# A change to a kernel

A Trainium2 kernel in raw Bass. Each change is traced through the code before it is run; then its result is given, and at the end why.

## The inputs

From the reference program:

~~~python
kernel_name = 'mk_decoder_preln_d1_seqx_r4_d495e4'
~~~

The reference program's inputs, by name, type and shape:

~~~text
x: float32 [2, 1024, 256]
ctx_1024: float32 [2, 154, 256]
fside_Bx16xSxS2_0: float32 [2, 16, 1024, 154]
mask_Bx16xSxS2_bk1: bool [2, 16, 1024, 154]
L0_attn_w_qkv: float32 [256, 768]
L0_attn_w_out: float32 [512, 256]
L0_attn_alpha: float32 [16]
L0_attn_beta: float32 [16]
L0_xattn_Wq: float32 [256, 1024]
L0_xattn_bq: float32 [1024]
L0_xattn_Wk: float32 [256, 1024]
L0_xattn_bk: float32 [1024]
L0_xattn_Wv: float32 [256, 1024]
L0_xattn_bv: float32 [1024]
L0_xattn_Wo: float32 [1024, 256]
L0_xattn_bo: float32 [256]
L0_ffn_gate_w: float32 [8, 256]
L0_ffn_gate_b: float32 [8]
L0_ffn_w1: float32 [8, 256, 352]
L0_ffn_b1: float32 [8, 352]
L0_ffn_w3: float32 [8, 256, 352]
L0_ffn_b3: float32 [8, 352]
L0_ffn_w2: float32 [8, 352, 256]
L0_ffn_b2: float32 [8, 256]
L0_ffn_sw1: float32 [256, 352]
L0_ffn_sb1: float32 [352]
L0_ffn_sw3: float32 [256, 352]
L0_ffn_sb3: float32 [352]
L0_ffn_sw2: float32 [352, 256]
L0_ffn_sb2: float32 [256]
~~~

## The kernel

This version passes the check below. Parts that the changes do not touch are left out, as marked.

~~~python
from collections import namedtuple
from contextlib import ExitStack
import numpy as np
import concourse.bass as bass
from concourse import mybir
ALU = mybir.AluOpType
ACT = mybir.ActivationFunctionType
AX = mybir.AxisListType
F32 = mybir.dt.float32
U8 = mybir.dt.uint8
I32 = mybir.dt.int32
U32 = mybir.dt.uint32
P = 128
B = 2
S = 1024
D = 256
N = B * S
NT = N // P
NCH = 4
CT = 512
H = 16
SK = 154
SP = 160
PW = 2 * SK
NE = 8
F = 352
MT = [(0, 128), (128, 128), (256, 96)]
BIG = 3.0e38
RG = 17 * P
NF = 2 * N // P
MIXED = (18, 22, 26, 30)
NX = len(MIXED)
NS = NF + NX
FULL = [s for s in range(NS) if s not in MIXED]
ADD = [s + sum(m < s for m in MIXED) for s in range(NS)]
LAST = [a + (s in MIXED) for s, a in enumerate(ADD)]
XW = D + 2
NA = 16
XROWS = NE * RG + 2 * NX * P
ZROWS = N + NE * P + 2 * NX * P
NU = NT // 2
NR = 8
class Signal:
    def __init__(self, sem, events):
        self.sem = sem
        self.at = {event: n + 1 for n, event in enumerate(events)}
        self.count = 0
    def __getitem__(self, event):
        return self.at[event]
    def next(self, event):
        self.count += 1
        assert self.at[event] == self.count, (event, self.count)
        return self.sem, 1
class Steps:
    def __init__(self, sem):
        self.sem = sem
        self.count = 0
    def next(self):
        self.count += 1
        return self.sem, 1
class Waits:
    def __init__(self, engine):
        self.engine = engine
        self.past = {}
    def wait_ge(self, sem, n):
        if n > self.past.get(id(sem), 0):
            self.engine.wait_ge(sem, n)
            self.past[id(sem)] = n
Use = namedtuple("Use", "i e empty filled drained")
class Banks:
    def __init__(self):
        self.turn = 0
        self.fills = [0] * 8
        self.drains = [0] * 8
        self.given = [(i, 0) for i in range(8)]
        self.use = {}
    def fill(self, key, i, back):
        e, empty = self.given[i]
        self.fills[i] += 1
        self.given[i] = (back, self.drains[back])
        self.use[key] = Use(i, e, empty, self.fills[i], self.drains[back])
        return self.use[key]
    def take(self, key, drains=1):
        i = self.turn % 8
        self.turn += 1
        self.drains[i] += drains
        return self.fill(key, i, i)
    def take_pair(self, key):
        if self.turn % 8 == 7:
            self.turn += 1
        i = self.turn % 8
        self.turn += 2
        self.drains[i] += 1
        return self.fill((*key, 0), i, i), self.fill((*key, 1), i + 1, i)
    def __getitem__(self, key):
        return self.use[key]
NORMS = [(1, 0), (1, 1), (1, 2), (1, 3), (2, 0), (2, 1), (2, 2), (3, 0), (2, 3), (3, 1), (3, 2), (3, 3)]
SLOT = {kc: i % 3 for i, kc in enumerate(NORMS)}
BETWEEN = {2: (2, 2), 3: (3, 0), 4: (2, 3), 5: (3, 1), 7: (3, 2)}
FILL = {3: (0, 0), 4: (0, 1), 5: (1, 0), 6: (1, 1)}
CONTENTS = [(0,), (1,), ()]
TRIOS = [(0, 3), (3, 6), (6, 8)]
ORDER = [2 * j + r for lo, hi in TRIOS for r in range(2) for j in range(lo, hi)]
CROSSED = [ORDER[i ^ (i // 4 % 2)] for i in range(H)]
PHI = [("k", 0), ("k", 1), ("q", 0), ("q", 1)]
SPLIT = [(1, 0), (3, 3)]
SHARED = [(c, half) for c in range(NCH) for half in range(2)]
def rows_read(s):
    return 16 * sum(1 + 2 * (r in MIXED) for r in range(s % NR, s + 1, NR))
def heads_of(t):
    return [(0, 8), (8, H)] if t in (0, 14) else [(0, H)]
def rows(v, n):
    return v.rearrange("(a n) -> a n", a=1).broadcast_to([P, n])
def per_token(v):
    return v.rearrange("p (t a) -> p t a", a=1).broadcast_to([P, 4, NE])
def per_expert(v):
    return v.rearrange("p (a n) -> p a n", a=1).broadcast_to([P, 4, NE])
def by_slot(v, n):
    return v.rearrange("p (s a) -> p s a", a=1).broadcast_to([P, n, NE])
def by_end(v, n):
    return v.rearrange("p (a n) -> p a n", a=1).broadcast_to([P, n, NE])
def decoder(nc, A, xs, out):
    with ExitStack() as ctx:
        def sb(name, shape, dt=F32):
            return ctx.enter_context(nc.sbuf_tensor(name, shape, dt))
        def sem(name):
            return ctx.enter_context(nc.semaphore(name))
        def signal(name, events):
            return Signal(sem(name), events)
        pb = ctx.enter_context(nc.psum_tensor("pb", [P, 8, 512], F32))
        full = [sem(f"full{i}") for i in range(8)]
        free = [sem(f"free{i}") for i in range(8)]
        bank = Banks()
# ... lines 134 to 137 left out
        xn = sb("xn", [P, 2, 4, XW])
        xnT = sb("xnT", [P, 3, 2, CT])
        st = sb("st", [P, 4, 6])
        mv = sb("mv", [P, 2, 4, 2])
# ... lines 142 to 192 left out
        KV = sb("KV", [P, NE * 960])
# ... lines 194 to 230 left out
        runs = [R1[:, a:a + 4096].rearrange("p (w j n) -> p w j n", w=2, j=4) for a in (3072, 8192)]
        tmps = [R1[:, 7168:8192], R2[:, 1024:2048]]
        den = R3[:, 5632:5632 + P]
        qT = R1[:, 0:2048].rearrange("p (j n) -> p j n", j=8)
# ... lines 235 to 242 left out
        xnf = xn[:, :, :, :].rearrange("p b i n -> p (b i n)")
        xnTf = xnT[:, :, :, :].rearrange("p r k n -> p (r k n)")
        wqf = wq[:, :, :].rearrange("p k n -> p (k n)")
        wof = wo[:, :, :].rearrange("p j n -> p (j n)")
# ... lines 247 to 276 left out
        helped = signal("helped", SPLIT)
        decay = signal("decay", ["add", "recip", "max"])
        decexp = signal("decexp", [0])
        phi = signal("phi", [(c, *p) for c in range(NCH) for p in PHI])
# ... lines 281 to 307 left out
        def added(a):
            return 16 * (a // 2 + 1)
        def spent(kc):
            k, c = kc
            return bank[("pj", c, "q", 1) if k == 1 else ("q", 2 * c + 1, 7) if k == 2 else ("sm", c, 1, 2)]
        block = ctx.enter_context(nc.Block())
        @block.tensor
        def _(e):
            w = Waits(e)
            def turned(k, c):
                for h in range(2):
                    u = bank.take(("xnT", k, c, h))
                    w.wait_ge(in_id, 32)
                    w.wait_ge(normed.sem, normed[k, c])
                    if (k, c) in SPLIT:
                        w.wait_ge(helped.sem, helped[k, c])
                    w.wait_ge(free[u.e], u.empty)
                    b2 = NORMS.index((k, c)) % 2
                    for i in range(4):
                        ins = e.transpose(pb[:, u.i, i * P:(i + 1) * P], xn[:, b2, i, h * P:(h + 1) * P], ident[:, :])
                    ins.then_inc(full[u.i], 1)
            def await_xnT(k, c):
                for h in range(2):
                    u = bank["xnT", k, c, h]
                    w.wait_ge(free[u.i], u.drained)
            def keys(lo, hi):
                for j in range(lo, hi):
                    u = bank.take(("key", j))
                    w.wait_ge(in_ctx, 16)
                    w.wait_ge(in_wk[j // 4], 16)
                    w.wait_ge(free[u.e], u.empty)
                    for k in range(2):
                        ins = e.matmul(pb[:, u.i, 0:PW], wk[:, k, j * P:(j + 1) * P], ctxT[:, k, :, 0:SK],
                                       start=(k == 0), stop=(k == 1))
                    ins.then_inc(full[u.i], 1)
            def contents(b):
                w.wait_ge(in_ctx, 16)
                w.wait_ge(in_wv, 16)
                for n in range(2):
                    u = bank.take(("con", b, n))
                    w.wait_ge(free[u.e], u.empty)
                    for k in range(2):
                        ins = e.matmul(pb[:, u.i, :], ctxT[:, k, b, 0:P], wv[:, k, 512 * n:512 * n + 512],
                                       start=(k == 0), stop=(k == 1))
                    ins.then_inc(full[u.i], 1)
                u = bank.take(("con", b, 2))
                w.wait_ge(free[u.e], u.empty)
                for k in range(2):
                    for r in range(4):
                        ins = e.matmul(pb[32 * r:32 * r + 32, u.i, 0:256], ctxT[:, k, b, P:SP],
                                       wv[:, k, :].rearrange("p (g r n) -> p g r n", g=4, r=4)[:, :, r, :],
                                       start=(k == 0), stop=(k == 1))
                ins.then_inc(full[u.i], 1)
            def project(c, name, blk, col):
                r = SLOT[1, c]
                u = bank.take(("pj", c, name, blk))
                await_xnT(1, c)
                w.wait_ge(in_wqkv, 16)
                w.wait_ge(free[u.e], u.empty)
                for k in range(2):
                    ins = e.matmul(pb[:, u.i, :], wqkv[:, k, col * P:(col + 1) * P], xnT[:, r, k, :],
                                   start=(k == 0), stop=(k == 1))
                ins.then_inc(full[u.i], 1)
            def scan_rest(c):
                project(c, "kv", 0, 4)
                project(c, "k", 1, 3)
                project(c, "kv", 1, 5)
                for blk in range(2):
                    project(c, "q", blk, blk)
            def densum(c):
                u = bank.take(("den", c))
                w.wait_ge(in_cst, 48)
                w.wait_ge(free[u.e], u.empty)
                for j in range(4):
                    w.wait_ge(qks.sem, qks[c, j // 2])
                    for t in range(4):
                        ins = e.matmul(pb[32 * t:32 * t + 32, u.i, 0:P], sel[:, j, :],
                                       runs[c % 2][:, 0, j, t * P:(t + 1) * P], start=(j == 0), stop=(j == 3))
                ins.then_inc(full[u.i], 1)
            def divided(c):
                quarters = [bank.take(("div", c, t)) for t in range(4)]
                w.wait_ge(dened.sem, dened[c])
                for u in quarters:
                    w.wait_ge(free[u.e], u.empty)
                for j in range(4):
                    for t, u in enumerate(quarters):
                        ins = e.matmul(pb[:, u.i, j * P:(j + 1) * P], selT[32 * t:32 * t + 32, j, :],
                                       den[32 * t:32 * t + 32, :], start=True, stop=True)
                        if j == 3:
                            ins.then_inc(full[u.i], 1)
            def mixed(c, between=None):
                w.wait_ge(in_wout, 16)
                for h in range(2):
                    if h and between is not None:
                        turned(*between)
                    u = bank.take(("mix", c, h))
                    w.wait_ge(free[u.e], u.empty)
                    for t in (2 * h, 2 * h + 1):
                        d = bank["div", c, t]
                        w.wait_ge(free[d.i], d.drained)
                        for j in range(4):
                            ins = e.matmul(pb[:, u.i, t % 2 * D:t % 2 * D + D],
                                           runs[c % 2][:, 1, j, t * P:(t + 1) * P], wout[:, j, :],
                                           start=(j == 0), stop=(j == 3))
                    ins.then_inc(full[u.i], 1)
            def queries(u8, js=range(8)):
                c = u8 // 2
                r, cols = SLOT[2, c], slice(u8 % 2 * 256, u8 % 2 * 256 + 256)
                await_xnT(2, c)
                w.wait_ge(in_wq, 16)
                for j in js:
                    u = bank.take(("q", u8, j))
                    w.wait_ge(free[u.e], u.empty)
                    for k in range(2):
                        ins = e.matmul(pb[:, u.i, 0:256], wq[:, k, j * P:(j + 1) * P], xnT[:, r, k, cols],
                                       start=(k == 0), stop=(k == 1))
                    ins.then_inc(full[u.i], 1)
# ... lines 425 to 442 left out
            def gate(c):
                r = SLOT[3, c]
                u = bank.take(("gate", c))
                await_xnT(3, c)
                w.wait_ge(in_sm, 224)
                w.wait_ge(free[u.e], u.empty)
                for k in range(2):
                    for i in range(4):
                        ins = e.matmul(pb[32 * i:32 * i + 32, u.i, 0:P], gw[:, k, :], xnT[:, r, k, i * P:(i + 1) * P],
                                       start=(k == 0), stop=(k == 1))
                ins.then_inc(full[u.i], 1)
            def gate_turned(c):
                u = bank.take(("gateT", c))
                d = bank["gate", c]
                w.wait_ge(free[d.i], d.drained)
                w.wait_ge(free[u.e], u.empty)
                e.transpose(pb[:, u.i, 0:P], gl[:, :], ident[:, :]).then_inc(full[u.i], 1)
            def weights_turned(u8, hf, k):
                u = bank.take(("pT", u8, hf, k))
                w.wait_ge(free[u.e], u.empty)
                for i in range(2):
                    n = 2 * k + i
                    lo = P * (8 * hf + n) if n < 8 else 2048 + P * (2 * hf + n - 8)
                    for q in range(2):
                        w.wait_ge(scaled.sem, scaled[2 * u8 + q, hf])
                        ins = e.transpose(pb[:, u.i, (2 * i + q) * P:(2 * i + q + 1) * P], wts[q][:, lo:lo + P],
                                          ident[:, :])
                ins.then_inc(full[u.i], 1)
# ... lines 471 to 473 left out
                def turned_in(n):
                    d = bank["pT", u8, hf, n // 2]
                    w.wait_ge(free[d.i], d.drained)
                    return pT[:, hf, n, :]
# ... lines 478 to 506 left out
            def combined(u8):
                w.wait_ge(in_wo, 32)
                for q in range(2):
                    u = bank.take(("wo", u8, q))
                    w.wait_ge(free[u.e], u.empty)
                    for j in range(8):
                        d = bank["av", u8, j // 4, j // 2 % 2, 0]
                        w.wait_ge(free[d.i], d.drained)
                        ins = e.matmul(pb[:, u.i, 0:D], oT[:, j, q * P:(q + 1) * P], wo[:, j, :],
                                       start=(j == 0), stop=(j == 7))
                    ins.then_inc(full[u.i], 1)
            def combined_by_halves(u8):
                tiles = [bank.take(("wo", u8, q)) for q in range(2)]
                for hf in range(2):
                    for q, u in enumerate(tiles):
                        w.wait_ge(free[u.e], u.empty)
                        for j in range(4 * hf, 4 * hf + 4):
                            d = bank["av", u8, hf, j // 2 % 2, 0]
                            w.wait_ge(free[d.i], d.drained)
                            ins = e.matmul(pb[:, u.i, 0:D], oT[:, j, q * P:(q + 1) * P], wo[:, j, :],
                                           start=(j == 0), stop=(j == 7))
                        if hf:
                            ins.then_inc(full[u.i], 1)
            def place(c):
                u = bank.take(("place", c))
                gt2 = gt[:, :, :].rearrange("p t n -> p (t n)")
                w.wait_ge(zeroed.sem, zeroed["ones"])
                w.wait_ge(gated.sem, gated[c])
                w.wait_ge(free[u.e], u.empty)
                e.matmul(pb[:, u.i, 0:32], tri, gt2, start=True, stop=True)
                e.matmul(pb[:, u.i, 32:64], ones[:, :], gt2, start=True, stop=True).then_inc(full[u.i], 1)
            def shared_mm(c, half, third=None, amid=None):
                r, cols = SLOT[3, c], slice(half * 256, half * 256 + 256)
                await_xnT(3, c)
                w.wait_ge(in_sm, 224)
                for m, (lo, mw) in enumerate(MT):
                    u = bank.take(("sm", c, half, m))
                    w.wait_ge(free[u.e], u.empty)
                    for q, wm in enumerate((sw1, sw3)):
                        for k in range(2):
                            ins = e.matmul(pb[0:mw, u.i, q * 256:q * 256 + 256], wm[:, k, lo:lo + mw],
                                           xnT[:, r, k, cols], start=(k == 0), stop=(k == 1))
                    ins.then_inc(full[u.i], 1)
                    if m == third:
                        amid()
            def shared_out(c, half, amid=None):
                for i in range(2):
                    u = bank.take(("so", c, half, i))
                    w.wait_ge(free[u.e], u.empty)
                    for m, (lo, mw) in enumerate(MT):
                        w.wait_ge(hZs.sem, hZs[c, half, m])
                        ins = e.matmul(pb[:, u.i, 0:D], hZof[2 * c + half][0:mw, m, i * P:(i + 1) * P],
                                       sw2[0:mw, m, :], start=(m == 0), stop=(m == 2))
                    ins.then_inc(full[u.i], 1)
                    if i == 0 and amid is not None:
                        amid()
            def idle_products():
                w.wait_ge(zeroed.sem, zeroed["ones"])
                for _ in range(16):
                    e.matmul(pb[:, 7, 0:P], ones[:, :], ones[:, :], start=True, stop=True)
# ... lines 567 to 626 left out
            def expert(s):
                if s in MIXED:
                    return
                f = FULL.index(s)
                w.wait_ge(slots.sem, slots["early" if f < NA else "late"])
                w_reg[s] = e.value_load(sei[0:1, 0, f:f + 1], min_val=0, max_val=NE - 1)
            def rows_turned(s):
                u = bank.take(("xsT", s))
                w.wait_ge(in_row[s % NR], rows_read(s))
                w.wait_ge(free[u.e], u.empty)
                for k in range(2):
                    ins = e.transpose(pb[:, u.i, k * P:(k + 1) * P], xsl[:, s % NR, k * P:(k + 1) * P], ident[:, :])
                ins.then_inc(full[u.i], 1)
            def hidden(s):
                d = bank["xsT", s]
                w.wait_ge(free[d.i], d.drained)
                w.wait_ge(in_ew, 304)
                for q in range(2):
                    u = bank.take(("hid", s, q))
                    w.wait_ge(free[u.e], u.empty)
                    for k in range(2):
                        ins = e.matmul(pb[:, u.i, 0:F], xsT[:, s % 2, k, :],
                                       ew13[:, bass.ds(w_reg[s] * 1408 + q * 704 + k * F, F)],
                                       start=(k == 0), stop=(k == 1))
                    ins.then_inc(full[u.i], 1)
            def hidden_mixed(s):
# ... lines 653 to 656 left out
                for q in range(2):
                    u = bank.take(("hid", s, q))
                    w.wait_ge(free[u.e], u.empty)
                    for k in range(2):
# ... lines 661 to 664 left out
            def hidden_turned(s):
                u = bank.take(("hT", s))
                w.wait_ge(hsilu.sem, hsilu[s])
                w.wait_ge(free[u.e], u.empty)
                for m, (lo, mw) in enumerate(MT):
                    ins = e.transpose(pb[0:mw, u.i, m * P:(m + 1) * P], sZ[:, s % 2, lo:lo + mw], ident[:, :])
                ins.then_inc(full[u.i], 1)
            def results(s):
                u = bank.take(("y", s))
                d = bank["hT", s]
                w.wait_ge(free[d.i], d.drained)
                w.wait_ge(in_ew2, 256)
                w.wait_ge(free[u.e], u.empty)
                for m, (lo, mw) in enumerate(MT):
                    ins = e.matmul(pb[:, u.i, 0:D], sT[0:mw, s % 2, m, :],
                                   ew2[0:mw, bass.ds(w_reg[s] * 768 + m * D, D)], start=(m == 0), stop=(m == 2))
                ins.then_inc(full[u.i], 1)
            def results_mixed(s):
                g = MIXED.index(s) % 2
                u = bank.take(("y", s))
                d = bank["hT", s]
                w.wait_ge(free[d.i], d.drained)
                w.wait_ge(free[u.e], u.empty)
                for m, (lo, mw) in enumerate(MT):
                    for h in range(2):
                        ins = e.matmul(pb[64 * h:64 * h + 64, u.i, 0:D], sT[0:mw, s % 2, m, 64 * h:64 * h + 64],
                                       mw2[g][h][0:mw, m, :], start=(m == 0), stop=(m == 2))
                ins.then_inc(full[u.i], 1)
            rows_turned(0)
            shared_out(3, 0)
            for s in range(NS + 2):
                if s + 1 < NS:
                    rows_turned(s + 1)
                if s == 0:
                    expert(0)
                if s in MIXED:
                    hidden_mixed(s)
                elif s < NS:
                    hidden(s)
                if s + 1 < NS:
                    expert(s + 1)
                if s == 0:
                    shared_out(3, 1)
                if s == NS:
                    results(s - 2)
                if 1 <= s <= NS:
                    hidden_turned(s - 1)
                if s - 2 in MIXED:
                    results_mixed(s - 2)
                elif s >= 2 and s != NS:
                    results(s - 2)
        @block.scalar
        def _(e):
            w = Waits(e)
            def turned(k, c):
                r = SLOT[k, c]
                n = NORMS.index((k, c))
                if n >= 3:
                    d = spent(NORMS[n - 3])
                    w.wait_ge(full[d.i], d.filled)
                for h in range(1 if n == 0 else 2):
                    u = bank["xnT", k, c, h]
                    w.wait_ge(full[u.i], u.filled)
                    e.copy(xnT[:, r, h, :], pb[:, u.i, :]).then_inc(free[u.i], 1)
            def normalise(k, c):
                n = NORMS.index((k, c))
                if n >= 2:
                    d = bank[("xnT", *NORMS[n - 2], 1)]
                    w.wait_ge(full[d.i], d.filled)
                    w.wait_ge(to_xs, 128 * sum(kc[0] == 3 for kc in NORMS[:n - 1]))
                w.wait_ge(rooted.sem, rooted[(k, c), 3])
                for i in range(2 if (k, c) in SPLIT else 4):
                    ins = e.activation(xn[:, n % 2, i, 0:D], x[:, 4 * c + i, :], ACT.Identity,
                                       bias=nm[:, n % 2, i:i + 1], scale=rs[:, n % 2, i:i + 1])
                ins.then_inc(*normed.next((k, c)))
            def keys(lo, hi):
                w.wait_ge(in_bqk, 16)
                for j in range(lo, hi):
                    u = bank["key", j]
                    w.wait_ge(full[u.i], u.filled)
                    e.activation(kT[:, :, j, :], pb[:, u.i, 0:PW].rearrange("p (b k) -> p b k", b=B), ACT.Identity,
                                 bias=bqk[:, 1, j:j + 1]).then_inc(free[u.i], 1)
            def contents(b):
                for n in range(2):
                    u = bank["con", b, n]
                    w.wait_ge(full[u.i], u.filled)
                    e.copy(vm[b][:, 8 * n:8 * n + 8, :], pb[:, u.i, :].rearrange("p (h n) -> p h n", h=8)
                           ).then_inc(free[u.i], 1)
                u = bank["con", b, 2]
                w.wait_ge(full[u.i], u.filled)
                e.copy(vr[b], pb[:, u.i, 0:256].rearrange("p (g n) -> p g n", g=4)).then_inc(free[u.i], 1)
            def scan(c, kinds):
                for name, blk in kinds:
                    u = bank["pj", c, name, blk]
                    w.wait_ge(full[u.i], u.filled)
                    if c or name == "q":
                        w.wait_ge(phi.sem, phi[c, name, blk] - 2)
                    tmp = tmps[blk]
                    e.activation(tmp[:, 0:512], pb[:, u.i, :], ACT.Exp)
                    e.activation(tmp[:, 512:1024], pb[:, u.i, :], ACT.Relu).then_inc(free[u.i], 1)
            def queries(u8, js=range(8)):
                w.wait_ge(bq.sem, bq[0])
                if u8 == 1:
                    w.wait_ge(qks.sem, qks[3, 1])
                    w.wait_ge(qkv.sem, qkv[3, 1])
                    w.wait_ge(run.sem, run[3, 1, 3])
                if u8 > 1:
                    for t in (2 * u8 - 2, 2 * u8 - 1):
                        for r in range(2):
                            d = bank["s", t, 2, r]
                            w.wait_ge(full[d.i], d.filled)
                for j in js:
                    u = bank["q", u8, j]
                    w.wait_ge(full[u.i], u.filled)
                    e.activation(qTs[u8][:, j, :], pb[:, u.i, 0:256], ACT.Identity, bias=bq8[:, j:j + 1],
                                 scale=0.125).then_inc(free[u.i], 1)
            def exps(t, heads):
                a4 = t % 4
                for hs in heads_of(t):
                    if hs[0] <= heads[0] < hs[1]:
                        w.wait_ge(topped.sem, topped[t, hs, 2])
                for h in heads:
                    ins = e.activation(att[t % 3][:, h, :], att[t % 3][:, h, :], ACT.Exp,
                                       bias=mx[:, a4, 1, h:h + 1], accum_out=mx[:, a4, 2, h:h + 1])
                    if h == H - 1:
                        ins.then_inc(*raised.next(t))
            def evacuate(u8, hf, lo, hi):
                for i in range(4 if u8 else 0):
                    d = bank["av", u8 - 1, hf, i // 2, i % 2]
                    w.wait_ge(full[d.i], d.filled)
                for k in range(lo, hi):
                    u = bank["pT", u8, hf, k]
                    w.wait_ge(full[u.i], u.filled)
                    e.copy(pT[:, hf, 2 * k:2 * k + 2, :], pb[:, u.i, :].rearrange("p (i q) -> p i q", i=2)).then_inc(free[u.i], 1)
            def gate(c):
                d = bank["gateT", c]
                w.wait_ge(free[d.i], d.drained)
                e.activation(lg[:, :, :], lg[:, :, :], ACT.Exp).then_inc(*gatexp.next(c))
            def shared_silu(c, half):
                for m, (lo, mw) in enumerate(MT):
                    u = bank["sm", c, half, m]
                    w.wait_ge(free[u.i], u.drained)
                    z = hZof[2 * c + half][0:mw, m, :]
                    e.activation(z, z, ACT.Silu).then_inc(*hZs.next((c, half, m)))
            def shared_first(c, half):
                n = 2 * c + half
                for m, (lo, mw) in enumerate(MT):
                    u = bank["sm", c, half, m]
                    if n:
                        d = bank["sm", (n - 1) // 2, (n - 1) % 2, m]
                        w.wait_ge(free[d.i], d.drained)
                    w.wait_ge(full[u.i], u.filled)
                    e.activation(hA[m][0:mw, :], pb[0:mw, u.i, 0:256], ACT.Identity,
                                 bias=b13[0:mw, 0, m:m + 1]).then_inc(*hAs.next((c, half, m)))
# ... lines 819 to 828 left out
            w.wait_ge(in_cst, 48)
            e.activation(dec2[:, :, :], dec[:, :, :], ACT.Exp, scale=-1.0).then_inc(*decexp.next(0))
            scan(0, PHI[0:1])
            normalise(1, 1)
# ... lines 833 to 894 left out
            def rows_turned(s):
                u = bank["xsT", s]
                if s >= 2:
                    d = bank["hid", s - 2, 1]
                    w.wait_ge(full[d.i], d.filled)
                w.wait_ge(full[u.i], u.filled)
                e.copy(xsT[:, s % 2, :, :], pb[:, u.i, 0:256].rearrange("p (k q) -> p k q", k=2)).then_inc(free[u.i], 1)
            def silu(s):
                w.wait_ge(hmul.sem, hmul[s])
                e.activation(sZ[:, s % 2, :], sZ[:, s % 2, :], ACT.Silu).then_inc(*hsilu.next(s))
            def hidden_turned(s):
                u = bank["hT", s]
                if s >= 2:
                    d = bank["y", s - 2]
                    w.wait_ge(full[d.i], d.filled)
                w.wait_ge(full[u.i], u.filled)
                e.copy(sT[:, s % 2, 0:2, :], pb[:, u.i, 0:256].rearrange("p (m q) -> p m q", m=2))
                e.copy(sT[0:96, s % 2, 2, :], pb[0:96, u.i, 256:384]).then_inc(free[u.i], 1)
# ... lines 913 to 948 left out
        def _(e):
            w = Waits(e)
            def stats(k, c, lo=0, hi=4):
                n = NORMS.index((k, c))
                if k == 1:
                    w.wait_ge(in_x[c], 32 if c == 0 else 16)
                else:
                    d = bank[("mix", c, (hi - 1) // 2) if k == 2 else ("wo", 2 * c + (hi - 1) // 2, (hi - 1) % 2)]
                    w.wait_ge(free[d.i], d.drained)
                if n >= 2:
                    w.wait_ge(rooted.sem, rooted[NORMS[n - 2], 3])
                for i in range(lo, hi):
                    t = 4 * c + i
                    e.bn_stats(st[:, i, :], x[:, t, :]).then_inc(*stat.next(((k, c), i, 0)))
                    w.wait_ge(stat.sem, stat[(k, c), i, 0])
                    e.bn_aggr(mv[:, n % 2, i, :], st[:, i, :]).then_inc(*stat.next(((k, c), i, 1)))
            def normalise(k, c):
                n = NORMS.index((k, c))
                if n >= 2:
                    d = bank[("xnT", *NORMS[n - 2], 1)]
                    w.wait_ge(full[d.i], d.filled)
                    w.wait_ge(to_xs, 128 * sum(kc[0] == 3 for kc in NORMS[:n - 1]))
                w.wait_ge(rooted.sem, rooted[(k, c), 3])
                for i in (2, 3):
                    ins = e.tensor_scalar(xn[:, n % 2, i, 0:D], x[:, 4 * c + i, :], rs[:, n % 2, i:i + 1],
                                          nm[:, n % 2, i:i + 1], ALU.mult, ALU.add)
                ins.then_inc(*helped.next((k, c)))
            def decays():
                w.wait_ge(decexp.sem, decexp[0])
                e.tensor_scalar(dec2[:, :, :], dec2[:, :, :], 1.0, None, ALU.add).then_inc(*decay.next("add"))
                w.wait_ge(decay.sem, decay["add"])
                e.reciprocal(dec2[:, :, :], dec2[:, :, :]).then_inc(*decay.next("recip"))
                w.wait_ge(decay.sem, decay["recip"])
                e.tensor_scalar(dec2[:, :, :], dec2[:, :, :], 1e-8, None, ALU.max).then_inc(*decay.next("max"))
            def keys():
                w.wait_ge(in_bqk, 16)
                e.tensor_scalar(bq8[:, :], bqk[:, 0, :], 0.125, None, ALU.mult).then_inc(*bq.next(0))
            def phi_of(c, name, blk):
                u = bank["pj", c, name, blk]
                w.wait_ge(free[u.i], u.drained)
                tmp = tmps[blk]
                e.scalar_tensor_tensor(out=(kb if name == "k" else qb)[:, blk, :], in0=tmp[:, 0:512], scalar=1.0,
                                       in1=tmp[:, 512:1024], op0=ALU.min, op1=ALU.add).then_inc(*phi.next((c, name, blk)))
            def times_value(c, blk):
                u = bank["pj", c, "kv", blk]
                w.wait_ge(full[u.i], u.filled)
                w.wait_ge(phi.sem, phi[c, "k", blk])
                e.tensor_tensor(kvb[:, blk, :], pb[:, u.i, :], kb[:, blk, :], ALU.mult).then_inc(free[u.i], 1)
            def running(c, v, blk):
                w.wait_ge(decay.sem, decay["max"])
                if c >= 2:
                    d = bank["mix", c - 2, 1]
# ... lines 1001 to 1004 left out
                if v:
                    d = bank["pj", c, "kv", blk]
                    w.wait_ge(free[d.i], d.drained)
                for f in range(2):
# ... lines 1009 to 1012 left out
            def scan(c):
                if c:
                    w.wait_ge(qkv.sem, qkv[c - 1, 1])
                for blk in range(2):
                    phi_of(c, "k", blk)
                    running(c, 0, blk)
                    times_value(c, blk)
                    running(c, 1, blk)
                w.wait_ge(run.sem, run[c, 1, 3])
                if c % 2 == 0:
                    e.tensor_copy(carry[:, :, 0:4], runs[c % 2][:, :, :, CT - 1]).then_inc(*carried.next(c))
            def products(c, v):
                w.wait_ge(phi.sem, phi[c, "q", 1])
                w.wait_ge(run.sem, run[c, 1, 3])
                if c % 2 == 0:
                    w.wait_ge(carried.sem, carried[c])
                for f in range(2):
                    r = runs[c % 2][:, v, 2 * f:2 * f + 2, :]
                    e.tensor_tensor(r, r, qb, ALU.mult).then_inc(*(qkv if v else qks).next((c, f)))
            def densum(c):
                u = bank["den", c]
                w.wait_ge(full[u.i], u.filled)
                if c:
                    for t in range(4):
                        d = bank["div", c - 1, t]
                        w.wait_ge(full[d.i], d.filled)
                e.tensor_scalar(den, pb[:, u.i, 0:P], 1e-6, None, ALU.max).then_inc(free[u.i], 1)
                w.wait_ge(free[u.i], u.drained)
                e.reciprocal(den, den).then_inc(*dened.next(c))
            def divided(c):
                w.wait_ge(qkv.sem, qkv[c, 1])
                for t in range(4):
                    u = bank["div", c, t]
                    r = runs[c % 2][:, 1, :, t * P:(t + 1) * P]
                    w.wait_ge(full[u.i], u.filled)
                    e.tensor_tensor(r, pb[:, u.i, :].rearrange("p (j n) -> p j n", j=4), r, ALU.mult
                                    ).then_inc(free[u.i], 1)
            def mixed(c):
                for h in range(2):
                    u = bank["mix", c, h]
                    t = 4 * c + 2 * h
                    w.wait_ge(full[u.i], u.filled)
                    e.tensor_tensor(x[:, t:t + 2, :], pb[:, u.i, :].rearrange("p (t n) -> p t n", t=2), x[:, t:t + 2, :],
                                    ALU.add).then_inc(free[u.i], 1)
# ... lines 1057 to 1076 left out
            def mask(t, hs):
                s, (lo, hi) = t % 2, hs
                d = bank["s", t, 2, 0]
                w.wait_ge(in_mk[s], 16 * (t // 2 + 1))
                w.wait_ge(free[d.i], d.drained)
                e.scalar_tensor_tensor(out=att[t % 3][:, lo:hi, :], in0=mk[:, s, lo:hi, :], scalar=-BIG,
                                       in1=att[t % 3][:, lo:hi, :], op0=ALU.mult, op1=ALU.add
                                       ).then_inc(*masked.next((t, hs)))
            def top(t, hs):
                a4, (lo, hi) = t % 4, hs
                w.wait_ge(masked.sem, masked[t, hs])
                e.tensor_reduce(mx[:, a4, 0, lo:hi], att[t % 3][:, lo:hi, :], AX.X, ALU.max
                                ).then_inc(*topped.next((t, hs, 0)))
                w.wait_ge(topped.sem, topped[t, hs, 0])
# ... lines 1091 to 1096 left out
            def total(t):
                w.wait_ge(raised.sem, raised[t])
                e.reciprocal(mx[:, t % 4, 3, :], mx[:, t % 4, 2, :]).then_inc(*summed.next(t))
# ... lines 1100 to 1112 left out
            def attended(u8, qs=(0, 1)):
                w.wait_ge(xbo.sem, xbo[u8])
                for q in qs:
                    u = bank["wo", u8, q]
                    t = 2 * u8 + q
                    w.wait_ge(full[u.i], u.filled)
                    e.tensor_tensor(x[:, t, :], pb[:, u.i, 0:D], x[:, t, :], ALU.add).then_inc(free[u.i], 1)
            def step(op, *args, **kw):
                w.wait_ge(chain.sem, chain.count)
                op(*args, **kw).then_inc(*chain.next())
            def logits(c):
                u = bank["gate", c]
                w.wait_ge(full[u.i], u.filled)
                e.tensor_copy(gl[:, :], pb[:, u.i, 0:P]).then_inc(free[u.i], 1)
            def gate(c, amid=None):
# ... lines 1128 to 1132 left out
                w.wait_ge(full[u.i], u.filled)
                step(e.tensor_reduce, gm[:, :], lg4, AX.X, ALU.max)
                w.wait_ge(chain.sem, chain.count)
                e.tensor_tensor(lg[:, :, :], lg4, per_token(gm[:, :]), ALU.subtract).then_inc(free[u.i], 1)
# ... lines 1137 to 1143 left out
                for i, ox in enumerate((o1, o2)):
                    o = ox[:, 4 * c:4 * c + 4, :]
                    step(e.tensor_reduce, gm[:, :], ga[:, :, :], AX.X, ALU.max)
                    step(e.tensor_tensor, gt[:, :, :], ga[:, :, :], per_token(gm[:, :]), ALU.is_ge)
                    step(e.tensor_tensor, gt[:, :, :], gt[:, :, :], per_expert(iot[:, :]), ALU.mult)
                    step(e.tensor_reduce, gm[:, :], gt[:, :, :], AX.X, ALU.max)
                    step(e.tensor_tensor, o, per_expert(iot[:, :]), per_token(gm[:, :]), ALU.is_equal)
                    step(e.tensor_tensor, gt[:, :, :], o, lg[:, :, :], ALU.mult)
# ... lines 1152 to 1173 left out
                step(e.tensor_tensor, ga[:, :, :], ga[:, :, :], per_expert(eoff[:, :]), ALU.add)
                for i, ox in enumerate((o1, o2)):
                    step(e.tensor_tensor, gt[:, :, :], ga[:, :, :], ox[:, 4 * c:4 * c + 4, :], ALU.mult)
                    step(e.tensor_reduce, posf[:, i, :], gt[:, :, :], AX.X, ALU.add)
                w.wait_ge(chain.sem, chain.count)
                e.tensor_copy(pos[:, c, :, :], posf[:, :, :]).then_inc(*placed.next(c))
            def await_hZ(n):
                if n == 5:
                    d = bank["q", 7, 7]
                else:
                    r = n - 2 if n > 5 else n - 1
                    d = bank["so", r // 2, r % 2, 1]
                w.wait_ge(full[d.i], d.filled)
            def shared_act(c, half):
                n = 2 * c + half
                if n:
                    await_hZ(n)
                for m, (lo, mw) in enumerate(MT):
                    u = bank["sm", c, half, m]
                    w.wait_ge(hAs.sem, hAs[c, half, m])
                    e.scalar_tensor_tensor(out=hZof[n][0:mw, m, :], in0=pb[0:mw, u.i, 256:512],
                                           scalar=b13[0:mw, 1, m:m + 1], in1=hA[m][0:mw, :], op0=ALU.add, op1=ALU.mult
                                           ).then_inc(free[u.i], 1)
            def shared_held(c, half):
                n = 2 * c + half
                await_hZ(n)
                for m, (lo, mw) in enumerate(MT):
                    u = bank["sm", c, half, m]
                    d = bank["sm", (n - 1) // 2, (n - 1) % 2, m]
                    w.wait_ge(free[d.i], d.drained)
                    w.wait_ge(full[u.i], u.filled)
                    e.tensor_scalar(hA[m][0:mw, :], pb[0:mw, u.i, 0:256], b13[0:mw, 0, m:m + 1], None, ALU.add
                                    ).then_inc(*hBs.next((half, m)))
                    w.wait_ge(hBs.sem, hBs[half, m])
                    e.scalar_tensor_tensor(out=hZof[n][0:mw, m, :], in0=pb[0:mw, u.i, 256:512],
                                           scalar=b13[0:mw, 1, m:m + 1], in1=hA[m][0:mw, :], op0=ALU.add, op1=ALU.mult
                                           ).then_inc(free[u.i], 1)
            def shared_out(c, half):
                w.wait_ge(xsb.sem, xsb[c])
                for i in range(2):
                    t = 4 * c + 2 * half + i
                    u = bank["so", c, half, i]
                    w.wait_ge(full[u.i], u.filled)
                    e.tensor_tensor(x[:, t, :], pb[:, u.i, 0:D], x[:, t, :], ALU.add).then_inc(free[u.i], 1)
            stats(1, 0)
            normalise(1, 0)
            u = bank["xnT", 1, 0, 1]
            w.wait_ge(full[u.i], u.filled)
            e.tensor_copy(xnT[:, SLOT[1, 0], 1, :], pb[:, u.i, :]).then_inc(free[u.i], 1)
            stats(1, 1)
            decays()
            keys()
            for c in range(NCH):
                scan(c)
                for blk in range(2):
                    phi_of(c, "q", blk)
                if c:
                    mixed(c - 1)
                products(c, 0)
                if c < 2:
                    stats(1, c + 2)
                else:
                    stats(2, c - 2)
                densum(c)
                products(c, 1)
                divided(c)
            scores(0)
            scores(1)
            for t in range(2):
                for hs in heads_of(t):
                    mask(t, hs)
                    top(t, hs)
            total(0)
            mixed(3)
            def amid_gate():
                total(15)
                attended(6)
                shared_held(2, 1)
            for u8 in range(1, NU):
                t0, t1 = 2 * u8, 2 * u8 + 1
                gating = (u8 - 3) // 2 if u8 >= 3 and u8 % 2 else None
                if u8 == 7:
                    stats(3, 2, 2, 4)
                scores(t0)
                if u8 > 1:
                    total(t0 - 1)
                    scores(t1)
                else:
                    stats(2, 2, 0, 2)
                    scores(t1, range(0, 2))
                    total(1)
                    scores(t1, range(2, 3))
                    stats(2, 2, 2, 4)
                if u8 == 4:
                    stats(2, 3)
                if gating is not None and u8 < 7:
                    stats(3, gating, 2, 4)
                if u8 == 7:
                    shared_out(*FILL[6])
# ... lines 1273 to 1341 left out
            def late_ends():
                w.wait_ge(prows.sem, prows[0])
                step(e.tensor_scalar, ntf[:, :], n_e, 63.0, None, ALU.add)
                step(e.tensor_copy, nti[:, :], ntf[:, :])
                step(e.tensor_single_scalar, nti[:, :], nti[:, :], 6, ALU.logical_shift_right)
                step(e.tensor_copy, n64[:, :], nti[:, :])
                step(e.tensor_single_scalar, nti[:, :], nti[:, :], 1, ALU.logical_shift_right)
                step(e.tensor_copy, ntf[:, :], nti[:, :])
                step(e.tensor_tensor, ntf[:, :], ntf[:, :], early[:, :], ALU.subtract)
            def late_jumps():
                step(e.tensor_tensor_scan, end[:, :], ones[:, 0:NE], ntf[:, :], 0.0, ALU.mult, ALU.add)
                step(e.tensor_scalar, end[:, :], end[:, :], float(NF - NA), None, ALU.min)
                step(e.tensor_copy, late[:, 0:1], end[:, 0:1])
                step(e.tensor_tensor, late[:, 1:NE], end[:, 1:NE], end[:, 0:NE - 1], ALU.subtract)
                step(e.tensor_tensor, whole[:, :], early[:, :], late[:, :], ALU.add)
                step(e.tensor_scalar, jump[:, :], whole[:, :], -1.0, float(RG // P), ALU.mult, ALU.add)
                step(e.tensor_tensor, jump[:, 0:NE - 1], jump[:, 0:NE - 1], early[:, 1:NE], ALU.add)
                step(e.tensor_tensor, cmp_, by_slot(slot[:, 0:NF - NA], NF - NA), by_end(end[:, :], NF - NA), ALU.is_ge)
# ... lines 1360 to 1372 left out
            def halves_ends():
                w.wait_ge(slots.sem, slots["late"])
                step(e.scalar_tensor_tensor, out=ntf[:, :], in0=whole[:, :], scalar=-2.0, in1=n64[:, :],
                     op0=ALU.mult, op1=ALU.add)
                step(e.tensor_tensor_scan, end[:, :], ones[:, 0:NE], ntf[:, :], 0.0, ALU.mult, ALU.add)
                step(e.tensor_scalar, jump[:, :], whole[:, :], -2.0, float(2 * RG // P), ALU.mult, ALU.add)
                step(e.tensor_tensor, jump[:, :], jump[:, :], ntf[:, :], ALU.subtract)
                step(e.scalar_tensor_tensor, out=jump[:, 0:NE - 1], in0=whole[:, 1:NE], scalar=2.0,
                     in1=jump[:, 0:NE - 1], op0=ALU.mult, op1=ALU.add)
                step(e.tensor_scalar, jump[:, NE - 1:NE], jump[:, NE - 1:NE], float(2 * NX), None, ALU.add)
                step(e.tensor_tensor, cmpH, by_slot(slot[:, 0:2 * NX], 2 * NX), by_end(end[:, :], 2 * NX), ALU.is_ge)
            def halves_slots():
                step(e.tensor_reduce, seH[:, 0, :], cmpH, AX.X, ALU.add)
                step(e.tensor_tensor, cmpH, cmpH, by_end(jump[:, :], 2 * NX), ALU.mult)
                step(e.tensor_reduce, seH[:, 1, :], cmpH, AX.X, ALU.add)
                step(e.tensor_tensor, seH[:, 1, :], seH[:, 1, :], slot[:, 0:2 * NX], ALU.add)
                step(e.tensor_scalar, seH[:, 1, :], seH[:, 1, :], whole[:, 0:1], whole[:, 0:1], ALU.add, ALU.add)
                step(e.tensor_scalar, seH[:, 1, :], seH[:, 1, :], 64.0, None, ALU.mult)
                step(e.tensor_scalar, seH[:, 0, :], seH[:, 0, :], float(NE - 1), None, ALU.min)
                w.wait_ge(chain.sem, chain.count)
                e.tensor_copy(hei[:, :, :], seH).then_inc(*slots.next("halves"))
# ... lines 1394 to 1433 left out
            def results(s):
                u = bank["y", s]
                w.wait_ge(full[u.i], u.filled)
                if s >= 4:
                    w.wait_ge(to_out[LAST[s - 4] % 2], added(LAST[s - 4]))
                w.wait_ge(weighed.sem, weighed[s])
                e.scalar_tensor_tensor(out=sY[:, s % 4, :], in0=pb[:, u.i, 0:D], scalar=xsl[:, s % NR, D + 1:D + 2],
                                       in1=yB[:, s % 2, :], op0=ALU.mult, op1=ALU.add).then_inc(free[u.i], 1)
# ... lines 1442 to 1476 left out
        def _(e):
            w = Waits(e)
            def add_bo(u8):
                w.wait_ge(in_wo, 32)
                for h in range(2):
                    d = bank["xnT", 2, u8 // 2, h]
                    w.wait_ge(free[d.i], d.drained)
                for t in (2 * u8, 2 * u8 + 1):
                    ins = e.tensor_tensor(x[:, t, :], x[:, t, :], boB[:, :], ALU.add)
                ins.then_inc(*xbo.next(u8))
# ... lines 1487 to 1516 left out
            def scatter_rows(c, k, i):
                e.indirect_dma_start(
                    out=xs, out_offset=bass.IndirectOffsetOnAxis(ap=pos[:, c, k, i:i + 1].bitcast(U32), axis=0),
                    in_=xn[:, NORMS.index((3, c)) % 2, i, :], in_offset=None).then_inc(to_xs, 16)
            def second_weights(c):
                w.wait_ge(to_xs, 128 * c + 64)
                e.tensor_copy(xn[:, NORMS.index((3, c)) % 2, :, D + 1], wsel[:, 1, :]).then_inc(*second.next(c))
                w.wait_ge(second.sem, second[c])
            def scatter(c, between=None):
                w.wait_ge(placed.sem, placed[c])
                w.wait_ge(to_xs, 128 * c)
                for i in range(4):
                    scatter_rows(c, 0, i)
                if between is not None:
                    add_bo(between)
                second_weights(c)
                for i in range(4):
                    scatter_rows(c, 1, i)
            def add_sb2(c):
                w.wait_ge(in_sm, 224)
                w.wait_ge(normed.sem, normed[3, c])
                if (3, c) in SPLIT:
                    w.wait_ge(helped.sem, helped[3, c])
                for t in range(4 * c, 4 * c + 4):
                    ins = e.tensor_tensor(x[:, t, :], x[:, t, :], sb2B, ALU.add)
                ins.then_inc(*xsb.next(c))
# ... lines 1543 to 1587 left out
            def add(a, rows, to):
                e.indirect_dma_start(out=out, out_offset=bass.IndirectOffsetOnAxis(ap=to.bitcast(U32), axis=0),
                                     in_=rows, in_offset=None, compute_op=ALU.add).then_inc(to_out[a % 2], 16)
# ... lines 1591 to 1617 left out
        def _(e):
            w = Waits(e)
            xv = A["x"].rearrange("b (t p) d -> p (b t) d", p=P)
            def fetch_side(t):
                s = t % 2
                if t >= 2:
                    d = bank["s", t - 2, 2, 0]
                    w.wait_ge(free[d.i], d.drained)
                e.dma_start(fs[:, s, :, :], A["fside"][t]).then_inc(in_fs[s], 16)
            def fetch_mask(t):
                s = t % 2
                if t >= 2:
                    w.wait_ge(masked.sem, masked[t - 2, heads_of(t - 2)[-1]])
                else:
                    for q in range(4):
                        d = bank["div", 3, q]
                        w.wait_ge(full[d.i], d.filled)
                e.dma_start(mk[:, s, :, :], A["mask"][t]).then_inc(in_mk[s], 16)
# ... lines 1636 to 1664 left out
            e.dma_start(xs[NE * RG:XROWS, :], A["pad"][NE * P:, :]).then_inc(pad_xs, 16)
            for key in (("con", B - 1, 2), ("pj", 3, "q", 1)):
                d = bank[key]
                w.wait_ge(full[d.i], d.filled)
            def fetch_w13(lo, hi):
                for ex in range(lo, hi):
                    for q, wm in enumerate(("L0_ffn_w1", "L0_ffn_w3")):
                        e.dma_start(ew13[:, ex * 1408 + q * 704:ex * 1408 + q * 704 + 704].rearrange(
                            "p (k n) -> p k n", k=2), A[wm][ex].rearrange("(k p) n -> p k n", p=P)).then_inc(in_ew, 16)
            def fetch_w2():
                for ex in range(NE):
                    e.dma_start(ew2[:, ex * 768:ex * 768 + 512].rearrange("p (k n) -> p k n", k=2),
                                A["L0_ffn_w2"][ex, 0:256].rearrange("(k p) n -> p k n", p=P)).then_inc(in_ew2, 16)
                    e.dma_start(ew2[0:96, ex * 768 + 512:ex * 768 + 768], A["L0_ffn_w2"][ex, 256:352]
                                ).then_inc(in_ew2, 16)
            def fetch_eb(lo, hi):
                e.dma_start(eb[:, lo * 960:hi * 960], A["ebias"][:, lo * 960:hi * 960].broadcast_to(
                    [P, (hi - lo) * 960])).then_inc(in_ew, 16)
            def base(c, to):
                d = bank["so", c, 1, 1]
                w.wait_ge(free[d.i], d.drained)
                e.dma_start(out[c * CT:c * CT + CT, :].rearrange("(t p) d -> p t d", p=P),
                            x[:, 4 * c:4 * c + 4, :]).then_inc(to, 16)
# ... lines 1688 to 1754 left out
def layout(inputs):
# ... lines 1756 to 1784 left out
    o["selT"] = np.tile(sel.transpose(2, 1, 0), (4, 1, 1))
    o["ident"] = np.eye(P, dtype=np.float32)
    o["cst"] = np.tile(np.array([1e-5, -0.5, -1.0, 0.0], np.float32), (P, 1))
    o["tri"] = np.triu(np.ones((P, P), np.float32), 1)
    o["eoff"] = np.tile(np.arange(NE).astype(np.float32) * RG, (P, 1))
    o["pace"] = np.tile(np.array([16 * ((ADD[s] - 1) // 2) for s in FULL[1:]] + [0], np.float32), (P, 1))
    o["slot"] = np.tile(np.arange(NF).astype(np.float32), (P, 1))
# ... lines 1792 to 1799 left out
    o["iota"] = np.tile(np.arange(8, 0, -1).astype(np.float32), (P, 1))
    return o
def kernel(**inputs):
# ... lines 1803 to 1806 left out
    for name, a in layout(inputs).items():
        arrays[f"in_{name}_dram"] = a
        aps[name] = nc.dram_tensor(f"in_{name}_dram", a.shape, mybir.dt.from_np(a.dtype), kind="ExternalInput").ap()
    out = nc.dram_tensor("out_0_dram", (ZROWS, D), F32, kind="ExternalOutput").ap()
    xs = nc.dram_tensor("xs_dram", (XROWS, XW), F32, kind="Internal").ap()
# ... lines 1812 to 1815 left out
~~~

## The check

Each version is built for the chip and then run in the instruction-level simulator with its race detector on. The run must end, and the outputs must be finite and agree with the reference within bounds. A version can fail by a data race, a semaphore race, a deadlock, NaN or inf, wrong values, a read of memory that it has not written, or a refusal by the build. The simulator fills memory that was never written with NaN and refuses most reads of bytes that still belong to an earlier tile.

## Change 1, to the kernel above

~~~diff
--- before.py
+++ after.py
@@ -360,11 +360,12 @@
                 ins.then_inc(full[u.i], 1)
             def project(c, name, blk, col):
                 r = SLOT[1, c]
-                u = bank.take(("pj", c, name, blk))
-                await_xnT(1, c)
+                u = bank.take(("pj", c, name, blk), 2 if (c, name, blk) == (0, "k", 0) else 1)
                 w.wait_ge(in_wqkv, 16)
                 w.wait_ge(free[u.e], u.empty)
                 for k in range(2):
+                    d = bank["xnT", 1, c, k]
+                    w.wait_ge(free[d.i], d.drained)
                     ins = e.matmul(pb[:, u.i, :], wqkv[:, k, col * P:(col + 1) * P], xnT[:, r, k, :],
                                    start=(k == 0), stop=(k == 1))
                 ins.then_inc(full[u.i], 1)
@@ -722,7 +723,7 @@
                 if n >= 3:
                     d = spent(NORMS[n - 3])
                     w.wait_ge(full[d.i], d.filled)
-                for h in range(1 if n == 0 else 2):
+                for h in range(2):
                     u = bank["xnT", k, c, h]
                     w.wait_ge(full[u.i], u.filled)
                     e.copy(xnT[:, r, h, :], pb[:, u.i, :]).then_inc(free[u.i], 1)
@@ -760,8 +761,10 @@
                     if c or name == "q":
                         w.wait_ge(phi.sem, phi[c, name, blk] - 2)
                     tmp = tmps[blk]
-                    e.activation(tmp[:, 0:512], pb[:, u.i, :], ACT.Exp)
-                    e.activation(tmp[:, 512:1024], pb[:, u.i, :], ACT.Relu).then_inc(free[u.i], 1)
+                    ins = e.activation(tmp[:, 0:512], pb[:, u.i, :], ACT.Exp)
+                    if (c, name, blk) != (0, "k", 0):
+                        ins = e.activation(tmp[:, 512:1024], pb[:, u.i, :], ACT.Relu)
+                    ins.then_inc(free[u.i], 1)
             def queries(u8, js=range(8)):
                 w.wait_ge(bq.sem, bq[0])
                 if u8 == 1:
@@ -1217,12 +1220,12 @@
                     e.tensor_tensor(x[:, t, :], pb[:, u.i, 0:D], x[:, t, :], ALU.add).then_inc(free[u.i], 1)
             stats(1, 0)
             normalise(1, 0)
-            u = bank["xnT", 1, 0, 1]
-            w.wait_ge(full[u.i], u.filled)
-            e.tensor_copy(xnT[:, SLOT[1, 0], 1, :], pb[:, u.i, :]).then_inc(free[u.i], 1)
             stats(1, 1)
             decays()
             keys()
+            u = bank["pj", 0, "k", 0]
+            w.wait_ge(full[u.i], u.filled)
+            e.tensor_scalar(tmps[0][:, 512:1024], pb[:, u.i, :], 0.0, None, ALU.max).then_inc(free[u.i], 1)
             for c in range(NCH):
                 scan(c)
                 for blk in range(2):
~~~

### Trace

1. The hunks, in order.
 - `project` (tensor): the key `("pj", 0, "k", 0)` now takes its bank with `drains` 2. `await_xnT(1, c)` is replaced by one wait on `free` per `k`, inside the matmul loop. Touches `free[...]`, `xnT[:, r, k, :]` and the bank ledger.
 - scalar `turned`: `range(2)` for every norm, so (1, 0) also copies `h = 1` from PSUM.
 - scalar `scan`: for (0, "k", 0) only the Exp remains, and it increments `free[u.i]`. Relu is skipped.
 - vector prologue: the copy of `xnT[:, SLOT[1, 0], 1, :]` and its wait on `full` go. After `keys()` a `tensor_scalar` max with 0.0 reads `pb[:, u.i, :]`, writes `tmps[0][:, 512:1024]` and increments `free[u.i]`.

2. Ledger of the changed take. `take` does `self.drains[i] += drains`, then `fill(key, i, i)` stores `given[i] = (i, drains[i])` and `drained = drains[i]`. If the bank stood at d drains, the key gets `empty = d`, `drained = d + 2`, and the next user gets `empty = d + 2`. Two increments now arrive: Exp on scalar and max on vector. The counts agree. For every other `pj` key the argument is 1, and Exp plus Relu still give one increment.

3. Can a waiter pass on the wrong one of the two unordered increments? The printed waiters are `phi_of`, with `w.wait_ge(free[u.i], u.drained)` = d + 2, and the next fill of the bank, with `empty` = d + 2. Both need both increments. A waiter for d is satisfied by increments made before this fill, since tensor itself waits for d before writing. No printed key carries the value d + 1. The semaphore side closes.

4. The per-`k` wait. For `k = 0`, `d = bank["xnT", 1, c, 0]` and the matmul reads `xnT[:, r, 0, :]`. For `k = 1` the half-1 bank is awaited before `xnT[:, r, 1, :]` is read. Each half is written by the `e.copy` that increments that very semaphore. At c = 0 the copies are `h = 0` then `h = 1` on scalar, one increment each, matching `take` with its default. At c = 3 the same lines hold, and later blocks find the waits already in `past`. The read-after-write is covered. The wait between start and stop matmuls leaves the group in its own bank, so no other start can clear its written bits.

5. Does the moved `h = 1` copy leave it written twice or not at all? The vector copy is removed and the scalar loop covers `h` in 0, 1 for n = 0. The destination `xnT[:, 0, 1, :]` is first written there. `bank["xnT", 1, 0, 1]` still has one drainer. Scalar waits for its `full` semaphore directly. Exactly one writer remains.

6. Waits lost with the removed vector block: only `full` of ("xnT", 1, 0, 1). The next vector work is `stats(1, 1)`, n = 1, which writes `st` and `mv[:, 1]`. The transposes use neither. `st` was used by vector itself in `stats(1, 0)`, and each aggregate signals `stat`. Vector's next writes to columns `0:D` of `xn` are in `normalise(3, 3)`, which waits for its own `full`. Scalar's `normalise(1, 2)` waits for `full` of ("xnT", 1, 0, 1) itself. Nothing printed leaned on the removed wait.

7. Could the new vector wait close a cycle? Vector waits for `full` of ("pj", 0, "k", 0). Tensor needs the two scalar copies, which need the transposes, which need `normed` and `helped[1, 0]`. Vector issues `normalise(1, 0)` earlier. `decays()` waits for `decexp`, which scalar issues before `scan(0, PHI[0:1])` and without needing the new instruction. The old code blocked in `phi_of(0, "k", 0)` on a later event of the same chain. The tensor prologue order and the `rooting` lines are left out but not altered. No cycle appears.

8. Scratch `tmps[0]`, columns 512 to 1023. Writer: vector max. Reader: `phi_of(0, "k", 0)` after `free >= drained`, which includes vector's own increment, so the same-engine read-after-write is held by a semaphore. Next writer: scalar's Relu for (0, "q", 0), after `phi[0, "q", 0] - 2`. Events run k0, k1, q0, so this is 3 - 2 = 1, the phi of k0, which follows the max. For c = 1, "k", 0 the value is 5 - 2 = 3, the phi of q0. The scratch is ordered in both directions, and Exp writes the disjoint left half.

9. Operand legality and value: max(x, 0.0) equals Relu. The source is one PSUM tensor of 512 fp32, one bank, and the destination is fp32 in SBUF. The immediate form with `None` as second scalar matches `e.tensor_scalar(bq8[:, :], ..., None, ALU.mult)`. Both are legal.

10. What orders the two readers of the bank? Scalar: `w.wait_ge(full[u.i], u.filled)` then Exp over `pb[:, u.i, :]`. Vector: the same wait, then max over `pb[:, u.i, :]`. Same bank, same 128 partitions, different engines. For c = 0, "k", the condition `if c or name == "q"` is false, so scalar has no further wait. Vector waits on nothing scalar signals after Exp. `decexp` comes before Exp, so it orders nothing between the readers.

11. Can they meet in time? Vector must finish three small `dec2` operations and `keys()` after `decexp`, while scalar may already wait on the projection. If the projection completes after vector has arrived, both are released by one `full` increment. Exp takes about 186 + 0.833 × 512 = 613 ns and the vector read about 0.5 µs, so they overlap. If vector arrives late, overlap depends on timing, but no semaphore forbids it.

12. Is a read against a read harmless? The Trainium skill's PSUM page says no: two different engines on one bank and quadrant at once raise `PSUM_COLLISION`, ScalarE read with VectorE read included, and readers mostly get wrong data. The printed code elsewhere splits such reads: `shared_first` signals `hAs`, and `shared_act` waits on it before reading columns 256:512 of the same bank. The old Exp and Relu ran on one engine. The old xnT split used two different banks. This edge is absent for the new pair.

13. Weighing. Counts, scratch, xnT hand-over, legality and progress all close. One fault stands: unordered scalar and vector reads of the bank of ("pj", 0, "k", 0), early in the run. Ordinary memory hazards do not include read against read, so whether the detector counts it is the remaining doubt. By the bank rule it is a conflict, and the forecast is a PSUM bank conflict reported as a race.

Verdict before the run: it fails with a data race (chance of passing: 38 in 100).

### Result

The version failed with a data race.

~~~text
PsumBankConflict: PSUM bank conflict (core 0): DVE READ(pb) and the earlier Activation READ(pb) both use PSUM bank 4, partitions 0-31, and nothing orders them: the earlier instruction is Activation instruction #15 and engine DVE is only synchronized with Activation instructions through #14.
Prior Instruction I-4562 : ACT Activation wait:S[full4]>=1 out=[dt.float32@R1_set+7168:[[12288, 128], [1, 512]]] in=[dt.float32@pb_set+2048:[[4096, 128], [1, 512]], 0, 1, 0] func=ActivationFunctionType.Exp  update:S[free4]++1
Current Instruction I-6200 : DVE TensorScalarPtr wait:S[full4]>=1 out=[dt.float32@R1_set+7680:[[12288, 128], [1, 512]]] in=[dt.float32@pb_set+2048:[[4096, 128], [1, 512]], 0] op0=AluOpType.max reverse0=False op1=AluOpType.bypass reverse1=False apply_transpose=False is_tensor_scalar_addr=False is_scalar_tensor_tensor=False is_tensor_tensor_scan=False negate_second_output=False  update:S[free4]++1
~~~

## Trying a fix

Step 10 found this: the Exp (Activation instruction #15) and the DVE max each wait only for `full4` >= 1 and read bank 4. Vector must also await the Exp's own `free` increment, the first of two, so `u.drained - 1`.

~~~diff
--- before.py
+++ after.py
@@ -1226,4 +1226,5 @@
             u = bank["pj", 0, "k", 0]
             w.wait_ge(full[u.i], u.filled)
+            w.wait_ge(free[u.i], u.drained - 1)
             e.tensor_scalar(tmps[0][:, 512:1024], pb[:, u.i, :], 0.0, None, ALU.max).then_inc(free[u.i], 1)
             for c in range(NCH):
~~~

The max now follows the Exp, whose increment is the only one that can bring `free` to `drained - 1`; vector's own comes after the wait. The Exp needs nothing from the max, so no cycle forms, and `phi_of` and the next fill still await both. What remains is a fault in left-out prologue lines that the early stop hid, for instance another use of the scratch; that seems unlikely. Chance of passing: 90 in 100.

The patched version passed the check.

The run confirms that ordering the max behind the Exp cures the fault in the simulator; the patched version was not run on a chip. The split of Exp and max, the two drains, the per-`k` waits and the moved copy all stay. Given up is the overlap of the two reads of that bank. The printed code shows no other place to mend, and the left-out prologue brought no second fault.

## Why change 1 failed

The deciding rule is the Trainium skill's PSUM page: two engines may not touch one PSUM bank and quadrant at once, and two reads count. Before the change, Exp and Relu both ran on the scalar engine, whose queue kept them in order. The fault is real on a chip whenever the two reads overlap in time: the page reports ScalarE read with VectorE read raising `PSUM_COLLISION` on 20 of 20 executes when their streams overlap, mostly with wrong data.

The trace in hindsight. The trace's forecast was right. Step 10 decided it, and step 12 supplied the read-against-read rule. Step 2 is wrong in a detail of its last sentence: the `kv` keys of `pj` get their one increment from `times_value`, not from Exp and Relu; the counts still agree. Step 11 compares unlike times: 613 ns is the whole Exp, while "about 0.5 µs" fits only the streaming of 512 elements at 0.96 GHz. For the whole vector instruction the skill's PSUM-to-SBUF row gives (120 + 512) / 0.96, about 658 ns; the overlap stands. The result settles step 13's doubt whether the detector counts two reads. Step 7 leaned on the unprinted tensor prologue and `rooting`. The patched version keeps the per-`k` wait, the moved `h = 1` copy and the two drains and ran to the end, which supports steps 2 to 7. The patch waits for the d + 1 of step 3; that is safe because vector's own increment comes after that wait.

To carry over. When one of two accesses to a PSUM bank and quadrant moves to another engine, look for a wait that orders the two, even if both only read or touch different columns. A shared `full` wait and a drain count raised to 2 order each reader with the filler and the next user, not with each other.
